# A change to a kernel

A Trainium2 kernel in Tile for eight cores. Each change is traced through the code before it is run; then its result is given, and at the end why.

## The inputs

From the reference program:

~~~python
kernel_name = 'mk_vit_tower_d1_tok_img768_r4_be7ed4'
~~~

The reference program's inputs, by name, type and shape, before any split over the cores:

~~~text
x: bfloat16 [64, 224, 224, 3]
L0_tok_W: bfloat16 [768, 192]
L0_tok_b: bfloat16 [192]
L0_attn_Wq: bfloat16 [192, 192]
L0_attn_Wk: bfloat16 [192, 192]
L0_attn_Wv: bfloat16 [192, 192]
L0_attn_Wproj: bfloat16 [192, 192]
L0_ffn_Wr: bfloat16 [192, 8]
L0_ffn_w1: bfloat16 [8, 192, 768]
L0_ffn_w3: bfloat16 [8, 192, 768]
L0_ffn_w2: bfloat16 [8, 768, 192]
L0_ffn_s1: bfloat16 [192, 768]
L0_ffn_s3: bfloat16 [192, 768]
L0_ffn_s2: bfloat16 [768, 192]
~~~

## The kernel

This version passes the check below.

~~~python
import numpy as np
import concourse.bass as bass
import concourse.tile as tile
from concourse import mybir
from concourse.libnrt import PhysicalAddress, get_dma_mask_from_physical, logical_to_physical_core_id
from concourse.kernels.custom_comms.mesh import tile_mesh_alltoall_device
BF = mybir.dt.bfloat16
F16 = mybir.dt.float16
F32 = mybir.dt.float32
U32 = mybir.dt.uint32
A = mybir.AluOpType
AF = mybir.ActivationFunctionType
AX = mybir.AxisListType
CAPS = [640, 512, 512, 448, 448, 448, 448, 384]
NTL = [-(-c // 128) for c in CAPS]
BASES = [128 * sum(NTL[:r]) for r in range(8)]
NT = sum(NTL)
NL = 64
CAPACITY = 3920.0
ERF_MIN = -1.0 + 3 * 2.0**-24
GROUPS = [list(range(8))]
T = 98
def input_shard_spec():
    return {"x": (("core_a", "core_b", "hbm"), None, None, None)}
def _consts():
    half = 8
    freq = 1.0 / 10000.0 ** (np.arange(half) / half)
    ang = np.arange(196)[None, :] * freq[:, None]
    cos, sin = np.cos(ang), np.sin(ang)
    tab = np.zeros((128, 196), np.float32)
    for p in range(128):
        i = p % 32
        if i < 16:
            tab[p] = 0.5 * cos[i // 2]
        else:
            i -= 16
            tab[p] = 0.5 * sin[i // 2] * (-1.0 if i % 2 == 0 else 1.0)
    dup = np.zeros((128, 128), np.float32)
    for k in range(128):
        for m in range(128):
            if k // 32 == m // 32 and k % 16 == m % 16:
                dup[k, m] = 1.0
    tri = np.triu(np.ones((128, 128), np.float32), 1)
    ones = np.ones((128, 128), np.float32)
    iota = np.tile(np.arange(128, dtype=np.float32)[None], (128, 1))
    c16 = np.concatenate([tab, dup, tri, ones, iota], 1)
    tokid = np.zeros((128, 16), np.float32)
    for t in range(16):
        tokid[:, t] = t // 2 * 196 + 2 * np.arange(128) + t % 2 + 1
    seg = np.ones((128, 8, 16), np.float32)
    seg[:, :, 0] = 0
    steps = np.zeros((128, 12, 3), np.float32)
    for i in range(12):
        steps[:, i, :] = 1.5 / 4 ** (i + 1) * np.arange(1, 4)
    io8 = np.tile(np.arange(8, dtype=np.float32)[None], (128, 1))
    bas = np.tile(np.array(BASES, np.float32)[None], (128, 1))
    cap = np.tile(np.array(CAPS, np.float32)[None], (128, 1))
    seg2 = np.ones((128, 128), np.float32)
    c32 = np.concatenate([seg.reshape(128, 128), steps.reshape(128, 36), io8, bas, cap, tokid, ones[:, :128], tri], 1)
    return c16, c32
def kernel(tc, ins, outs):
    nc = tc.nc
    V, S, G, PE = nc.vector, nc.scalar, nc.gpsimd, nc.tensor
    x = ins["x"]
    out = outs[0]
    c16np, c32np = _consts()
    c16d = nc.inline_tensor(c16np, name="c16tab")
    c32d = nc.inline_tensor(c32np, name="c32tab")
    with (
        tc.tile_pool(name="const", bufs=1) as cp,
        tc.tile_pool(name="wts", bufs=1) as wp,
        tc.tile_pool(name="act", bufs=1) as ap,
        tc.tile_pool(name="ovl", bufs=1) as op,
        tc.tile_pool(name="ovw", bufs=1) as ow,
        tc.tile_pool(name="work", bufs=2) as wk,
        tc.tile_pool(name="ps", bufs=2, space=bass.MemoryType.PSUM) as pp,
        tc.tile_pool(name="dr", bufs=1, space=bass.MemoryType.DRAM) as dp,
    ):
        def ps_sc(dt=F32):
            return pp.tile([128, 2, 512], F32, name="sc", tag="sc")
        def ps_mm(shape, dt=F32):
            return pp.tile(shape, dt, name="mm", tag="mm", bufs=3)
        def ps_py(shape):
            return pp.tile(shape, F32, name="py", tag="py", bufs=1)
        zb = cp.tile([128, 512], BF, name="zb")
        V.memset(zb[:], 0.0)
        fil = pp.tile([128, 512], F32, name="py", tag="py", bufs=1)
        for _ in range(10):
            PE.matmul(fil[:], lhsT=zb[:, 0:128], rhs=zb[:], start=True, stop=True)
        idf = cp.tile([128, 128], F16, name="idf")
        idb = cp.tile([128, 128], BF, name="idb")
        for idt in (idb, idf):
            G.memset(idt[:], 0.0)
            G.affine_select(
                idt[:], idt[:], pattern=[[-1, 128]], compare_op=A.not_equal, fill=1.0, base=0, channel_multiplier=1
            )
        c16 = cp.tile([128, 196 + 128 * 4], F16, name="c16")
        G.dma_start(c16[:], c16d[:, :])
        c32 = cp.tile([128, c32np.shape[1]], F32, name="c32")
        tab = c16[:, 0:196]
        dup = c16[:, 196:324]
        trih = c16[:, 324:452]
        onesh = c16[:, 452:580]
        ioth = c16[:, 580:708]
        seg = c32[:, 0:128]
        steps = c32[:, 128:164].rearrange("p (i j) -> p i j", j=3)
        io8 = c32[:, 164:172]
        basr = c32[:, 172:180]
        capr = c32[:, 180:188]
        tokid = c32[:, 188:204]
        ones32 = c32[:, 204:332]
        xt = op.tile([112, 8, 1344], BF, name="xt", offset=0)
        xv = x[:, :, :, :].rearrange("n (p a) w c -> n a p (w c)", a=2)
        def load_image(n):
            for a in range(2):
                nc.sync.dma_start(
                    xt[:, n, :].rearrange("p (w a f) -> p a w f", a=2, w=14)[:, a], xv[n, a].rearrange("p (w f) -> p w f", w=14)
                )
        load_image(0)
        Wt = wp.tile([96, 8, 192], BF, name="Wt")
        nc.sync.dma_start(Wt[:], ins["L0_tok_W"][:, :].rearrange("(k p) e -> p k e", p=96))
        bt = wp.tile([96, 192], BF, name="bt")
        V.memset(bt[:], 0.0)
        nc.sync.dma_start(bt[0:1, :], ins["L0_tok_b"][:].rearrange("(a e) -> a e", a=1))
        wl = wp.tile([96, 4, 2, 192], BF, name="wl")
        for i, nm in enumerate(["Wq", "Wk", "Wv", "Wproj"]):
            nc.sync.dma_start(wl[:, i], ins["L0_attn_" + nm][:, :].rearrange("(a p) e -> p a e", p=96))
        for n in range(1, 8):
            load_image(n)
        wra = wp.tile([128, 8], BF, name="wra")
        wrb = wp.tile([128, 8], BF, name="wrb")
        V.memset(wrb[:], 0.0)
        nc.sync.dma_start(wra[:], ins["L0_ffn_Wr"][0:128, :])
        nc.sync.dma_start(wrb[0:64, :], ins["L0_ffn_Wr"][128:192, :])
        nc.sync.dma_start(c32[:], c32d[:, :])
        def ffn_tiles(nm, base=None):
            def mk(sfx, shape, off):
                if base is None:
                    return wp.tile(shape, BF, name=nm + sfx)
                return ow.tile(shape, BF, name=nm + sfx, offset=base + off)
            return (
                mk("a1", [128, 768], 0),
                mk("a3", [128, 768], 1536),
                mk("b", [128, 768], 3072),
                mk("w2", [128, 6, 192], 4608),
            )
        def ffn_load(t, w1, w3, w2, eng):
            return [
                eng.dma_start(t[0][:], w1[0:128, :]),
                eng.dma_start(t[1][:], w3[0:128, :]),
                eng.dma_start(t[2][0:64, :], w1[128:192, :]),
                eng.dma_start(t[2][64:128, :], w3[128:192, :]),
                eng.dma_start(t[3][:], w2.rearrange("(k p) e -> p k e", p=128)),
            ]
        sh = ffn_tiles("sh")
        ffn_load(sh, ins["L0_ffn_s1"][:, :], ins["L0_ffn_s3"][:, :], ins["L0_ffn_s2"][:, :], nc.sync)
        ob = cp.tile([96, 128], BF, name="ob")
        V.memset(ob[:], 0.0)
        V.memset(ob[0:1, :], 1.0)
        mhalf = cp.tile([T, 2], F32, name="mhalf")
        V.memset(mhalf[:], -0.5)
        Kz = [ow.tile([128, 4, 3, 196], F16, name="Kz%d" % b, offset=4704 * b) for b in range(3)]
        for b in range(3):
            V.memset(Kz[b][:], 0.0)
        iox = cp.tile([T, 128, 32], F16, name="iox")
        G.tensor_copy(iox[:], ioth[:T].unsqueeze(2).to_broadcast([T, 128, 32]))
        x1b = [cp.tile([T, 2, 256], F16, name="x1b%d" % b) for b in range(2)]
        yfb = [cp.tile([T, 2, 256], F16, name="yfb%d" % b) for b in range(2)]
        for b in range(2):
            V.memset(x1b[b][:, :, 192:256], 0.0)
            V.memset(yfb[b][:, :, 192:256], 0.0)
        WqkA = wp.tile([128, 2, 384], BF, name="WqkA")
        WqkB = wp.tile([128, 2, 384], BF, name="WqkB")
        WvT = wp.tile([128, 2, 192], BF, name="WvT")
        WpT = wp.tile([128, 2, 192], BF, name="WpT")
        V.memset(WqkB[:], 0.0)
        V.memset(WvT[64:128, 1, :], 0.0)
        V.memset(WpT[64:128, 1, :], 0.0)
        def stage_prep():
            for i in range(4):
                tp = ps_mm([128, 2, 192], BF)
                for a in range(2):
                    PE.transpose(tp[:, 0, a * 96 : a * 96 + 96], wl[:, i, a, 0:128], idb[:96, :96])
                    PE.transpose(tp[0:64, 1, a * 96 : a * 96 + 96], wl[:, i, a, 128:192], idb[:96, :96])
                if i >= 2:
                    wT = WvT if i == 2 else WpT
                    V.tensor_copy(wT[:, 0], tp[:, 0])
                    V.tensor_copy(wT[0:64, 1], tp[0:64, 1])
                else:
                    cpy = V.tensor_copy if i == 0 else S.copy
                    for c in range(2):
                        hi = 128 if c == 0 else 64
                        dst = (WqkA if c == 0 else WqkB)[0:hi, i, :].rearrange("p (h i) -> p h i", i=32)
                        src = tp[0:hi, c, :].rearrange("p (h i) -> p h i", i=16)
                        cpy(dst[:, :, 0:16], src)
                        cpy(dst[:, :, 16:32:2], src[:, :, 1::2])
                        cpy(dst[:, :, 17:32:2], src[:, :, 0::2])
                yield
        h = ap.tile([T, 16, 192], F32, name="h")
        QU = op.tile([128, 2, 3, 1568], F16, name="QU", offset=21504)
        Ve = ap.tile([T, 16, 12, 17], F16, name="Ve")
        X2T = ap.tile([128, 2, 1568], F16, name="X2T")
        lg = ap.tile([T, 16, 8], F32, name="lg")
        X2d = dp.tile([1568, 256], F16, name="X2d")
        Yd = dp.tile([3136, 192], BF, name="Yd")
        V.memset(Ve[:, :, :, 16], 1.0)
        def ln_stats(n):
            st = wk.tile([T, 2, 6], F32, name="st")
            mv = wk.tile([T, 2, 2], F32, name="mv", bufs=3)
            rs = wk.tile([T, 2], F32, name="rs", bufs=3)
            for t in range(2):
                V.bn_stats(st[:, t, :], h[:, 2 * n + t, :])
            for t in range(2):
                V.bn_aggr(mv[:, t, :], st[:, t, :])
            V.tensor_scalar(rs[:], mv[:, :, 1], 1e-5, None, A.add)
            G.tensor_tensor(rs[:], rs[:], mhalf[:], A.pow)
            return mv, rs
        def transpose_in(src, dst, eng):
            tp = ps_mm([128, 2, 2, T], F16)
            for t in range(2):
                PE.transpose(tp[:, 0, t, :], src[:, t, 0:128], idf[:T, :T])
                PE.transpose(tp[:, 1, t, :], src[:, t, 128:256], idf[:T, :T])
            eng(dst, tp[:])
        mx = ap.tile([T, 16, 8], F32, name="mx")
        mi = ap.tile([T, 16, 8], U32, name="mi")
        def stage_embed(n):
            XT = wk.tile([96, 8, 14, 14], BF, name="XT")
            for hf in range(2):
                tp = ps_mm([96, 7, 112], BF)
                for j in range(7):
                    PE.transpose(tp[:, j, :], xt[:, n, (hf * 7 + j) * 96 : (hf * 7 + j) * 96 + 96], idb[:112, :112])
                dst = XT[:, :, :, hf * 7 : hf * 7 + 7].rearrange("p r h w -> p w h r")
                src = tp[:].rearrange("p w (h r) -> p w h r", r=8)
                if hf == 0:
                    V.tensor_copy(dst, src)
                else:
                    S.copy(dst, src)
                yield
            for t in range(2):
                ps = ps_mm([T, 192])
                for k in range(8):
                    PE.matmul(
                        ps[:],
                        lhsT=XT[:, k].rearrange("p h w -> p (h w)")[:, t::2],
                        rhs=Wt[:, k, :],
                        start=(k == 0),
                        stop=False,
                    )
                PE.matmul(ps[:], lhsT=ob[:, :T], rhs=bt[:], start=False, stop=True)
                S.copy(h[:, 2 * n + t, :], ps[:])
                if t == 0:
                    yield
            yield
            mv, rs = ln_stats(n)
            yield
            yield
            nb = wk.tile([T, 2], F32, name="nb")
            V.scalar_tensor_tensor(nb[:], mv[:, :, 0], -1.0, rs[:], A.mult, A.mult)
            for t in range(2):
                S.activation(
                    x1b[n % 2][:, t, 0:192], h[:, 2 * n + t, :], AF.Identity, bias=nb[:, t : t + 1], scale=rs[:, t : t + 1]
                )
            yield
        def stage_qkv(n):
            ts = slice(n * 196, n * 196 + 196)
            X1T = wk.tile([128, 2, 196], F16, name="X1T", bufs=2)
            transpose_in(x1b[n % 2], X1T[:].rearrange("p c (s t) -> p c t s", t=2), S.copy)
            yield
            for m in range(3):
                ps = ps_mm([128, 2, 196])
                for i in range(2):
                    for c, W in enumerate((WqkA, WqkB)):
                        PE.matmul(
                            ps[:, i, :],
                            lhsT=W[:, i, m * 128 : m * 128 + 128], rhs=X1T[:, c, :], start=(c == 0), stop=(c == 1),
                        )
                V.tensor_tensor(QU[:, :, m, ts], ps[:], tab.unsqueeze(1).to_broadcast([128, 2, 196]), A.mult)
                yield
            Kr = wk.tile([128, 3, 196], F16, name="Kr")
            for m0, nm in ((0, 2), (2, 1)):
                ps = ps_mm([128, nm, 196])
                PE.matmul(ps[:], lhsT=dup, rhs=QU[:, 1, m0 : m0 + nm, ts], start=True, stop=True)
                S.copy(Kr[:, m0 : m0 + nm, :], ps[:])
            for j in range(4):
                r = slice(32 * j, 32 * j + 32)
                nc.sync.dma_start(Kz[n % 3][r, j], Kr[r])
            yield
            ps = ps_mm([T, 2, 192])
            for t in range(2):
                tk = slice(t * T, t * T + T)
                for c in range(2):
                    PE.matmul(ps[:, t, :], lhsT=X1T[:, c, tk], rhs=WvT[:, c, :], start=(c == 0), stop=(c == 1))
            S.copy(Ve[:, 2 * n : 2 * n + 2, :, 0:16], ps[:].rearrange("p t (h i) -> p t h i", i=16))
            yield
        wts = {}
        ers = {}
        def do_weight(n, a):
            wt = wk.tile([T, 2, 3, T], BF, name="wt", bufs=4)
            wts[n, a] = wt
            V.tensor_scalar(wt[:].rearrange("p i b s -> p i (b s)"), ers.pop((n, a))[:], ERF_MIN, 1.0, A.max, A.add)
            G.affine_select(
                wt[:, :, 0::2, :],
                wt[:, :, 0::2, :],
                pattern=[[0, 2], [0, 2], [1, T]],
                compare_op=A.is_ge,
                fill=0.0,
                base=0,
                channel_multiplier=-1,
            )
        def do_score(n, a):
            ts = slice(n * 196, n * 196 + 196)
            t1 = slice(n * 196 + T, n * 196 + 196)
            sc = ps_sc()
            for i in range(2):
                PE.matmul(sc[:, i, 294:512], lhsT=zb[:, 0:128], rhs=zb[:, 0:218], start=True, stop=True)
            for i in range(2):
                m, j = (2 * a + i) // 4, (2 * a + i) % 4
                PE.matmul(sc[:T, i, 0:196], lhsT=Kz[n % 3][:, j, m, 0:T], rhs=QU[:, 0, m, ts], start=True, stop=True)
                PE.matmul(sc[:T, i, 196:294], lhsT=Kz[n % 3][:, j, m, T:196], rhs=QU[:, 0, m, t1], start=True, stop=True)
            er = wk.tile([T, 2, 294], F32, name="er", bufs=3)
            ers[n, a] = er
            S.activation(er[:], sc[:T, :, 0:294], AF.Erf)
        def do_av(n, a):
            if a == 0:
                pys[n] = pp.tile([T, 2, 12, 17], F32, name="py", tag="py", bufs=1)
            psy = pys[n]
            wt = wts.pop((n, a))
            for i in range(2):
                hd = 2 * a + i
                PE.matmul(psy[:, 0, hd, :], lhsT=wt[:, i, 0, :], rhs=Ve[:, 2 * n, hd, :], start=True, stop=True)
                PE.matmul(psy[:, 1, hd, :], lhsT=wt[:, i, 1, :], rhs=Ve[:, 2 * n, hd, :], start=True, stop=False)
                PE.matmul(psy[:, 1, hd, :], lhsT=wt[:, i, 2, :], rhs=Ve[:, 2 * n + 1, hd, :], start=False, stop=True)
        def do_norm(n):
            psy = pys.pop(n)
            rc = wk.tile([T, 2, 12], F32, name="rc")
            V.tensor_scalar(rc[:], psy[:, :, :, 16], 1e-6, None, A.max)
            V.reciprocal(rc[:], rc[:])
            V.tensor_tensor(
                yfb[n % 2][:, :, 0:192].rearrange("p t (h i) -> p t h i", i=16),
                psy[:, :, :, 0:16],
                rc[:].unsqueeze(3).to_broadcast([T, 2, 12, 16]),
                A.mult,
            )
        def stage_out(n):
            yT = wk.tile([128, 2, 196], F16, name="yT")
            transpose_in(yfb[n % 2], yT[:].rearrange("p c (t s) -> p c t s", t=2), S.copy)
            yield
            ps = ps_mm([T, 2, 192])
            for t in range(2):
                for c in range(2):
                    PE.matmul(ps[:, t, :], lhsT=yT[:, c, t::2], rhs=WpT[:, c, :], start=(c == 0), stop=(c == 1))
            V.tensor_tensor(h[:, 2 * n : 2 * n + 2, :], h[:, 2 * n : 2 * n + 2, :], ps[:], A.add)
            yield
            mv, rs = ln_stats(n)
            yield
            yield
            x2 = wk.tile([T, 2, 256], F16, name="x2")
            for t in range(2):
                V.tensor_scalar(
                    x2[:, t, 0:192], h[:, 2 * n + t, :], mv[:, t, 0:1], rs[:, t : t + 1], A.subtract, A.mult
                )
            V.tensor_copy(x2[:, :, 192:256], x2[:, :, 128:192])
            nc.sync.dma_start(X2d[n * 196 : n * 196 + 196, :].rearrange("(p t) f -> p t f", t=2), x2[:])
            yield
            yield
            transpose_in(x2, X2T[:, :, n * 196 : n * 196 + 196].rearrange("p c (t s) -> p c t s", t=2), S.copy)
            yield
            ps = ps_mm([T, 2, 8])
            for t in range(2):
                tk = slice(n * 196 + t * T, n * 196 + t * T + T)
                PE.matmul(ps[:, t, :], lhsT=X2T[:, 0, tk], rhs=wra[:], start=True, stop=False)
                PE.matmul(ps[:, t, :], lhsT=X2T[:, 1, tk], rhs=wrb[:], start=False, stop=True)
            V.tensor_copy(lg[:, 2 * n : 2 * n + 2, :], ps[:])
            for t in (2 * n, 2 * n + 1):
                V.max(mx[:, t, :], lg[:, t, :])
                V.max_index(mi[:, t, :], mx[:, t, :], lg[:, t, :])
            yield
        pys = {}
        A0 = [0, 3, 6, 10, 16, 22, 28, 34]
        C0 = [16 + 6 * n for n in range(8)]
        gens = {}
        def step(key):
            g = gens.get(key)
            if g is not None:
                try:
                    next(g)
                except StopIteration:
                    del gens[key]
        ENG = {mybir.EngineType.PE, mybir.EngineType.Activation, mybir.EngineType.DVE, mybir.EngineType.Pool}
        if True:
            gens["prep"] = stage_prep()
            for s in range(C0[7] + 21):
                for n in range(8):
                    k = s - A0[n]
                    if k == 0:
                        gens["a", n] = stage_embed(n)
                    if k == 8:
                        gens["b", n] = stage_qkv(n)
                    if s == C0[n] + 11:
                        gens["d", n] = stage_out(n)
                for n in range(8):
                    c = s - C0[n]
                    if 1 <= c < 7:
                        do_weight(n, c - 1)
                for n in range(8):
                    c = s - C0[n]
                    if 0 <= c < 6:
                        do_score(n, c)
                for key in sorted(gens, key=lambda q: q[1] if q != "prep" else 99):
                    step(key)
                for n in range(8):
                    c = s - C0[n]
                    if 3 <= c < 9:
                        do_av(n, c - 3)
                    if c == 9:
                        do_norm(n)
                if 1 <= s < C0[0]:
                    PE.matmul(fil[:], lhsT=zb[:, 0:128], rhs=zb[:], start=True, stop=True)
            assert not gens, list(gens)
        mif = ap.tile([T, 16, 2], F32, name="mif")
        V.tensor_copy(mif[:], mi[:, :, 0:2])
        wgt = ap.tile([T, 16, 2], F32, name="wgt")
        dl = ap.tile([T, 16, 2], F32, name="dl")
        V.tensor_tensor(dl[:, :, 0], mx[:, :, 0], mx[:, :, 1], A.subtract)
        V.tensor_tensor(dl[:, :, 1], mx[:, :, 1], mx[:, :, 0], A.subtract)
        S.activation(wgt[:], dl[:], AF.Sigmoid)
        oh = ap.tile([T, 2, 8, 16], F32, name="oh")
        for k in range(2):
            V.tensor_tensor(
                oh[:, k],
                mif[:, :, k].unsqueeze(1).to_broadcast([T, 8, 16]),
                io8[:T].unsqueeze(2).to_broadcast([T, 8, 16]),
                A.is_equal,
            )
        As = ap.tile([T, 8, 16], F32, name="As")
        V.tensor_tensor(As[:], oh[:, 0], oh[:, 1], A.add)
        scs = ap.tile([128, 8, 16], F32, name="scs")
        scr = ap.tile([128, 8, 16], F32, name="scr")
        tm = ap.tile([T, 2, 8, 16], F32, name="tm")
        V.memset(scs[:], -1.0)
        for k in range(2):
            V.tensor_tensor(tm[:, k], oh[:, k], wgt[:, :, k].unsqueeze(1).to_broadcast([T, 8, 16]), A.mult)
        V.tensor_tensor(tm[:, 0], tm[:, 0], tm[:, 1], A.add)
        V.scalar_tensor_tensor(scs[:T], As[:], -1.0, tm[:, 0], A.add, A.add)
        tile_mesh_alltoall_device(tc, scr[:], scs[:], replica_groups=GROUPS)
        Si = ap.tile([T, 8, 16], F32, name="Si")
        V.tensor_tensor_scan(
            Si[:].rearrange("p e t -> p (e t)"), seg[:T], As[:].rearrange("p e t -> p (e t)"), 0.0, A.mult, A.add
        )
        Sh = ap.tile([T, 3, 128], F16, name="Sh")
        V.tensor_tensor(Sh[:, 0, :], Si[:].rearrange("p e t -> p (e t)"), As[:].rearrange("p e t -> p (e t)"), A.subtract)
        V.tensor_copy(Sh[:, 1, :], As[:].rearrange("p e t -> p (e t)"))
        V.tensor_copy(Sh[:, 2, 0:8], Si[:, :, 15])
        psr = ps_py([T, 136])
        PE.matmul(psr[:, 0:128], lhsT=onesh[:T, :T], rhs=Sh[:, 0, :], start=True, stop=False)
        PE.matmul(psr[:, 0:128], lhsT=trih[:T, :T], rhs=Sh[:, 1, :], start=False, stop=True)
        PE.matmul(psr[:, 128:136], lhsT=onesh[:T, :T], rhs=Sh[:, 2, 0:8], start=True, stop=True)
        rk = ap.tile([T, 136], F32, name="rk")
        V.tensor_copy(rk[:], psr[:])
        rank = rk[:, 0:128].rearrange("p (e t) -> p e t", e=8)
        ne = rk[:, 128:136]
        key = ap.tile([T, 3, 8], F32, name="key")
        ei = ap.tile([T, 8], U32, name="ei")
        V.max(key[:, 1], ne)
        V.max_index(ei[:], key[:, 1], ne)
        V.tensor_copy(key[:, 2], ei[:])
        eid = ap.tile([T, 8], mybir.dt.int32, name="eid")
        V.tensor_copy(eid[:], ei[:])
        er8 = ap.tile([T, 3, 8, 8], F32, name="er8")
        V.tensor_tensor(
            er8[:, 0],
            key[:, 2].unsqueeze(1).to_broadcast([T, 8, 8]),
            io8[:T].unsqueeze(2).to_broadcast([T, 8, 8]),
            A.is_equal,
        )
        V.tensor_tensor(er8[:, 1], er8[:, 0], basr[:T].unsqueeze(1).to_broadcast([T, 8, 8]), A.mult)
        V.tensor_tensor(er8[:, 2], er8[:, 0], capr[:T].unsqueeze(1).to_broadcast([T, 8, 8]), A.mult)
        bc = ap.tile([T, 2, 8], F32, name="bc")
        V.tensor_reduce(bc[:], er8[:, 1:3], AX.X, A.add)
        ov = ap.tile([T, 6, 8], F32, name="ov")
        V.tensor_tensor(ov[:, 0], ne, bc[:, 1], A.subtract)
        V.tensor_scalar(ov[:, 1], ov[:, 0], 0.0, 127.0, A.max, A.add)
        ovi = ap.tile([T, 8], mybir.dt.int32, name="ovi")
        V.tensor_copy(ovi[:], ov[:, 1])
        V.tensor_scalar(ovi[:], ovi[:], 7, 7, A.logical_shift_right, A.logical_shift_left)
        V.tensor_copy(ov[:, 1], ovi[:])
        V.tensor_tensor_scan(ov[:, 3], ones32[:T, 0:8], ov[:, 1], 0.0, A.mult, A.add)
        V.tensor_tensor(ov[:, 4], ov[:, 3], ov[:, 1], A.subtract)
        V.scalar_tensor_tensor(ov[:, 4], ov[:, 4], float(NT * 128), bc[:, 0], A.add, A.subtract)
        V.tensor_tensor(ov[:, 4], ov[:, 4], bc[:, 1], A.subtract)
        ovn = ap.tile([T, 8], mybir.dt.int32, name="ovn")
        V.tensor_copy(ovn[:], ov[:, 3])
        V.tensor_scalar(ovn[:], ovn[:], 7, None, A.logical_shift_right)
        pos = ap.tile([T, 8, 16], F32, name="pos")
        t8 = lambda a: a.unsqueeze(2).to_broadcast([T, 8, 16])
        V.tensor_tensor(pos[:], rank, t8(bc[:, 1]), A.is_ge)
        V.tensor_tensor(pos[:], pos[:], t8(ov[:, 4]), A.mult)
        V.tensor_tensor(pos[:], pos[:], rank, A.add)
        V.tensor_tensor(pos[:], pos[:], t8(bc[:, 0]), A.add)
        pk = ap.tile([T, 2, 16], F32, name="pk")
        for k in range(2):
            V.tensor_tensor(tm[:, k], oh[:, k], pos[:], A.mult)
            V.tensor_reduce(pk[:, k], tm[:, k].rearrange("p e t -> p t e"), AX.X, A.add)
        lo = ap.tile([T, 3, 2, 16], mybir.dt.int32, name="lo")
        loh = ap.tile([T, 2, 2, 16], F16, name="loh")
        V.tensor_copy(lo[:, 2], pk[:])
        V.tensor_scalar(lo[:, 0], lo[:, 2], 127, None, A.bitwise_and)
        V.tensor_scalar(lo[:, 1], lo[:, 2], 7, None, A.logical_shift_right)
        V.tensor_copy(loh[:], lo[:, 0:2])
        tokh = ap.tile([T, 2, 16], F16, name="tokh")
        V.tensor_copy(tokh[:], tokid[:T].unsqueeze(1).to_broadcast([T, 2, 16]))
        lof = loh[:].rearrange("p a k t -> p a (k t)")
        gix = ap.tile([128, 32], U32, name="gix")
        six = ap.tile([128, 32], U32, name="six")
        def make_list(first, n, gix, six):
            OL = op.tile([T, 128, 32], F16, name="OL", offset=21504)
            OR = op.tile([T, 2, 32, 32], F16, name="OR", offset=29696)
            V.tensor_tensor(OL[:], iox[:], lof[:, 0].unsqueeze(1).to_broadcast([T, 128, 32]), A.is_equal)
            V.tensor_tensor(
                OR[:, 1, 0:n], iox[:, first : first + n], lof[:, 1].unsqueeze(1).to_broadcast([T, n, 32]), A.is_equal
            )
            V.tensor_tensor(
                OR[:, 0, 0:n],
                OR[:, 1, 0:n],
                tokh[:].rearrange("p k t -> p (k t)").unsqueeze(1).to_broadcast([T, n, 32]),
                A.mult,
            )
            psl = ps_py([128, 2, 32])
            for t in range(16):
                PE.matmul(psl[:, :, 0:n], lhsT=OL[:, :, 16 + t], rhs=OR[:, :, 0:n, 16 + t], start=(t == 0), stop=False)
            for t in range(16):
                PE.matmul(psl[:, 0, 0:n], lhsT=OL[:, :, t], rhs=OR[:, 0, 0:n, t], start=False, stop=(t == 15))
            L = ap.tile([128, 2, 32], F32, name="L")
            V.tensor_copy(L[:, :, 0:n], psl[:, :, 0:n])
            inv = ap.tile([128, 32], F32, name="inv")
            V.tensor_scalar(gix[:, 0:n], L[:, 0, 0:n], -1.0, 0.0, A.add, A.max)
            V.tensor_scalar(inv[:, 0:n], L[:, 0, 0:n], 0.0, 1048576.0, A.is_equal, A.mult)
            V.scalar_tensor_tensor(inv[:, 0:n], L[:, 0, 0:n], 2.0, inv[:, 0:n], A.mult, A.add)
            V.scalar_tensor_tensor(six[:, 0:n], inv[:, 0:n], -2.0, L[:, 1, 0:n], A.add, A.add)
        make_list(0, NT, gix, six)
        def expert_load(t, reg):
            w1 = ins["L0_ffn_w1"][bass.ds(reg, 1), :, :].rearrange("a p f -> (a p) f")
            w3 = ins["L0_ffn_w3"][bass.ds(reg, 1), :, :].rearrange("a p f -> (a p) f")
            w2 = ins["L0_ffn_w2"][bass.ds(reg, 1), :, :].rearrange("a p f -> (a p) f")
            return ffn_load(t, w1, w3, w2, nc.sync)
        ew = []
        for r in range(8):
            t = ffn_tiles("e%d" % r, 6912 * r)
            ew.append(t)
        def load_rank(r, after):
            for d in expert_load(ew[r], nc.sync.value_load(eid[0:1, r : r + 1], min_val=0, max_val=7)):
                if after is not None:
                    tc.add_manual_dep(
                        d.ins,
                        after.ins.name,
                        mybir.DependencyInfo(mybir.DependencyClass.Sync, mybir.DependencyReason.DATA),
                        reason="leave the DMA engines to the gathers",
                    )
        load_rank(0, None)
        load_rank(1, None)
        downs, gathers = [], []
        def ffn_up(w, XaT, N, hT, act_up=False):
            for m in range(6):
                if gathers:
                    gathers.pop(0)()
                ms = slice(m * 128, m * 128 + 128)
                sc = ps_sc()
                PE.matmul(sc[:, 0, 0:N], lhsT=w[0][:, ms], rhs=XaT[:, 0], start=True, stop=False)
                PE.matmul(sc[:, 1, 0:N], lhsT=w[1][:, ms], rhs=XaT[:, 0], start=True, stop=False)
                PE.matmul(sc[:, 0, 0:N], lhsT=w[2][0:64, ms], rhs=XaT[0:64, 1], start=False, stop=True)
                PE.matmul(sc[:, 1, 0:N], lhsT=w[2][64:128, ms], rhs=XaT[64:128, 1], start=False, stop=True)
                sg = wk.tile([128, 512], BF, name="sg", bufs=3)
                act = S.activation(sg[:, 0:N], sc[:, 0, 0:N], AF.Silu)
                if m == 0:
                    first_act = act
                if act_up:
                    su = wk.tile([128, 392], BF, name="su", bufs=3)
                    S.copy(su[:, 0:N], sc[:, 1, 0:N])
                    G.tensor_tensor(hT[:, m, 0:N], sg[:, 0:N], su[:, 0:N], A.mult)
                else:
                    V.tensor_tensor(hT[:, m, 0:N], sg[:, 0:N], sc[:, 1, 0:N], A.mult)
                if downs:
                    downs.pop(0)()
            return first_act
        def shared_down(hT, c, g):
            ps = ps_mm([T, 2, 192])
            for t in range(2):
                for k in range(6):
                    s0 = (2 * g + t) * T
                    PE.matmul(ps[:, t, :], lhsT=hT[:, k, s0 : s0 + T], rhs=sh[3][:, k, :], start=(k == 0), stop=(k == 5))
            i0 = 4 * c + 2 * g
            V.tensor_tensor(h[:, i0 : i0 + 2, :], h[:, i0 : i0 + 2, :], ps[:], A.add)
        scatters = []
        def gather(XgT, j, rows, idx):
            Xg = wk.tile([128, 256], F16, name="Xg", bufs=4)
            G.indirect_dma_start(
                out=Xg[:rows, :],
                out_offset=None,
                in_=X2d[:, :],
                in_offset=bass.IndirectOffsetOnAxis(ap=idx[:rows], axis=0),
            )
            tp = ps_mm([128, 2, 128], F16)
            PE.transpose(tp[:, 0, 0:rows], Xg[:rows, 0:128], idf[:rows, :rows])
            PE.transpose(tp[:, 1, 0:rows], Xg[:rows, 128:256], idf[:rows, :rows])
            S.copy(XgT[:, :, 128 * j : 128 * j + rows], tp[:, :, 0:rows])
        def down(w, hT, j, rows, idx):
            ps = ps_mm([128, 192])
            for k in range(6):
                PE.matmul(
                    ps[:rows, :], lhsT=hT[:, k, 128 * j : 128 * j + rows], rhs=w[3][:, k, :], start=(k == 0), stop=(k == 5)
                )
            yt = wk.tile([128, 192], BF, name="yt", bufs=4)
            S.copy(yt[:rows, :], ps[:rows, :])
            return G.indirect_dma_start(
                out=Yd[:, :],
                out_offset=bass.IndirectOffsetOnAxis(ap=idx[:rows], axis=0),
                in_=yt[:rows, :],
                in_offset=None,
                bounds_check=3135,
                oob_is_err=False,
            )
        def routed_down(r, hT, j, N, ti):
            sci = down(ew[r], hT, j, min(128, N - 128 * j), six[:, ti : ti + 1])
            tc.declare_no_dep(sci.ins, group="scatter", reason="the lists name every row of Yd at most once")
            tc.add_to_no_dep_group("scatter", sci.ins)
            scatters.append(sci)
        def start_gathers(r):
            XgT = op.tile([128, 2, 640], F16, name="XgT", offset=12288, bufs=2)
            for j in range(NTL[r]):
                ti = BASES[r] // 128 + j
                rows = min(128, CAPS[r] - 128 * j)
                gathers.append(lambda j=j, rows=rows, ti=ti: gather(XgT, j, rows, gix[:, ti : ti + 1]))
            return XgT
        for c in range(4):
            hT = op.tile([128, 6, 512], BF, name="hT", offset=0, bufs=2)
            if c == 3:
                XgT = start_gathers(0)
            ffn_up(sh, X2T[:, :, c * 392 : c * 392 + 392], 392, hT, act_up=True)
            for g in range(2):
                downs.append(lambda hT=hT, c=c, g=g: shared_down(hT, c, g))
        D = scr[:].rearrange("p s t -> p (s t)")
        lt = ap.tile([128, 1], F32, name="lt")
        V.memset(lt[:], -0.5)
        cd = ap.tile([128, 4], F32, name="cd")
        cn = ap.tile([128, 4], F32, name="cn")
        jk = ap.tile([128, 128], F32, name="jk")
        jk3 = ap.tile([128, 4], F32, name="jk3")
        ns = ap.tile([128, 1], F32, name="ns")
        for i in range(12):
            V.tensor_scalar(cd[:, 0:3], steps[:, i, :], lt[:], None, A.add)
            for j in range(3):
                V.tensor_scalar(jk[:], D, cd[:, j : j + 1], 0.0, A.is_ge, A.add, accum_out=cn[:, j : j + 1])
            ps = ps_py([128, 4])
            PE.matmul(ps[:, 0:3], lhsT=ones32, rhs=cn[:, 0:3], start=True, stop=True)
            V.tensor_scalar(jk3[:, 0:3], ps[:, 0:3], CAPACITY, 0.0, A.is_ge, A.add, accum_out=ns[:])
            V.scalar_tensor_tensor(lt[:], ns[:], float(1.5 / 4 ** (i + 1)), lt[:], A.mult, A.add)
        hi = ap.tile([128, 1], F32, name="hi")
        V.tensor_scalar(hi[:], lt[:], float(1.5 / 4**12), None, A.add)
        kg = ap.tile([128, 3, 128], F32, name="kg")
        V.tensor_scalar(kg[:, 0], D, hi[:], 0.0, A.is_ge, A.add, accum_out=cn[:, 3:4])
        V.tensor_scalar(kg[:, 1], D, lt[:], None, A.is_ge)
        V.tensor_tensor(kg[:, 1], kg[:, 1], kg[:, 0], A.subtract)
        tie = kg[:, 1].rearrange("p (c t) -> p c t", t=2)
        t2 = ap.tile([128, 2, 64], F32, name="t2")
        V.tensor_tensor(t2[:, 0], tie[:, :, 0], tie[:, :, 1], A.add)
        V.tensor_tensor_scan(t2[:, 1], ones32[:, 0:64], t2[:, 0], 0.0, A.mult, A.add)
        V.tensor_tensor(t2[:, 1], t2[:, 1], t2[:, 0], A.subtract)
        tieh = ap.tile([128, 2, 64], F16, name="tieh")
        V.tensor_copy(tieh[:], t2[:])
        ps = ps_py([128, 72])
        PE.matmul(ps[:, 0:64], lhsT=onesh, rhs=tieh[:, 1], start=True, stop=False)
        PE.matmul(ps[:, 0:64], lhsT=trih, rhs=tieh[:, 0], start=False, stop=True)
        PE.matmul(ps[:, 64:65], lhsT=ones32, rhs=cn[:, 3:4], start=True, stop=True)
        tr = ap.tile([128, 72], F32, name="tr")
        V.tensor_copy(tr[:, 0:65], ps[:, 0:65])
        V.tensor_scalar(tr[:, 0:64], tr[:, 0:64], tr[:, 64:65], None, A.add)
        ah = kg[:, 2].rearrange("p (c t) -> p c t", t=2)
        V.tensor_copy(ah[:, :, 0], tr[:, 0:64])
        V.tensor_tensor(ah[:, :, 1], tr[:, 0:64], tie[:, :, 0], A.add)
        V.tensor_scalar(kg[:, 2], kg[:, 2], CAPACITY, None, A.is_lt)
        V.tensor_tensor(kg[:, 2], kg[:, 2], kg[:, 1], A.mult)
        kp = ap.tile([128, 8, 16], F32, name="kp")
        kr = ap.tile([128, 8, 16], F32, name="kr")
        V.tensor_tensor(kp[:].rearrange("p s t -> p (s t)"), kg[:, 2], kg[:, 0], A.add)
        tile_mesh_alltoall_device(tc, kr[:], kp[:], replica_groups=GROUPS)
        for r in range(8):
            while gathers:
                gathers.pop(0)()
            cur = XgT
            chunks = [(0, CAPS[r])] if CAPS[r] <= 512 else [(0, 384), (384, CAPS[r] - 384)]
            for ci, (c0, N) in enumerate(chunks):
                hT = op.tile([128, 6, 512], BF, name="hT", offset=0, bufs=2)
                if ci == len(chunks) - 1 and r < 7:
                    XgT = start_gathers(r + 1)
                act = ffn_up(ew[r], cur[:, :, c0 : c0 + N], N, hT)
                if ci == 0 and r < 6:
                    load_rank(r + 2, act)
                for j in range(-(-N // 128)):
                    ti = (BASES[r] + c0) // 128 + j
                    downs.append(lambda r=r, hT=hT, j=j, N=N, ti=ti: routed_down(r, hT, j, N, ti))
        while downs:
            downs.pop(0)()
        nov = nc.values_load(ovn[0:1, 7:8], min_val=0, max_val=32)
        with tc.If(nov > 0):
            gix2 = ap.tile([128, 32], U32, name="gix2")
            six2 = ap.tile([128, 32], U32, name="six2")
            make_list(NT, 32, gix2, six2)
            ovf = ap.tile([T, 8], F32, name="ovf")
            V.tensor_copy(ovf[:], ovn[:])
            ovc = ap.tile([T, 32, 8], F32, name="ovc")
            V.tensor_tensor(
                ovc[:],
                ovf[:].unsqueeze(1).to_broadcast([T, 32, 8]),
                ioth[:T, 0:32].unsqueeze(2).to_broadcast([T, 32, 8]),
                A.is_le,
            )
            ovs = ap.tile([T, 32], F32, name="ovs")
            V.tensor_reduce(ovs[:], ovc[:], AX.X, A.add)
            ove = ap.tile([T, 32], mybir.dt.int32, name="ove")
            V.tensor_scalar(ove[:], ovs[:], 7.0, None, A.min)
            with tc.For_i(0, nov) as i:
                reg = nc.sync.value_load(ove[0:1, bass.ds(i, 1)], min_val=0, max_val=7)
                expert_load(sh, reg)
                gc = wk.tile([128, 2], U32, name="gc")
                V.tensor_copy(gc[:, 0:1], gix2[:, bass.ds(i, 1)])
                V.tensor_copy(gc[:, 1:2], six2[:, bass.ds(i, 1)])
                XgT = op.tile([128, 2, 640], F16, name="XgT", offset=12288, bufs=2)
                gather(XgT, 0, 128, gc[:, 0:1])
                hT = op.tile([128, 6, 512], BF, name="hT", offset=0, bufs=2)
                ffn_up(sh, XgT[:, :, 0:128], 128, hT)
                down(sh, hT, 0, 128, gc[:, 1:2])
        wf = ap.tile([T, 16, 2], F32, name="wf")
        for k in range(2):
            V.tensor_tensor(tm[:, k], oh[:, k], kr[:T], A.mult)
            V.tensor_reduce(wf[:, :, k], tm[:, k].rearrange("p e t -> p t e"), AX.X, A.add)
        V.tensor_tensor(wf[:], wf[:], wgt[:], A.mult)
        o = op.tile([T, 16, 192], BF, name="o", offset=33792)
        Yl = op.tile([T, 16, 2, 192], BF, name="Yl", offset=21504)
        for q in range(4):
            n2 = slice(2 * q, 2 * q + 2)
            ld = (nc.sync if q % 2 == 0 else S).dma_start(
                Yl[:].rearrange("p (n t) k f -> p n (t k) f", t=2)[:, n2], Yd[:, :].rearrange("(n p j) f -> p n j f", p=T, j=4)[:, n2]
            )
            for sci in scatters:
                tc.add_manual_dep(
                    ld.ins,
                    sci.ins.name,
                    mybir.DependencyInfo(mybir.DependencyClass.Sync, mybir.DependencyReason.DATA),
                    reason="reads all rows of Yd",
                )
        land = ow.tile([T, 7, 16, 192], BF, name="land", offset=0)
        NP = 8
        TP = 16 // NP
        for q in range(NP):
            for t in range(q * TP, q * TP + TP):
                V.scalar_tensor_tensor(h[:, t, :], Yl[:, t, 0, :], wf[:, t, 0:1], h[:, t, :], A.mult, A.add)
                V.scalar_tensor_tensor(o[:, t, :], Yl[:, t, 1, :], wf[:, t, 1:2], h[:, t, :], A.mult, A.add)
        ov_out = out[:, :, :].rearrange("(r n) (p t) f -> n p r (t f)", r=8, t=2)
        with tc.collective(replica_groups=GROUPS, shared_outs=[land[:]], sems=NP) as cc:
            cc.wait_entry_barrier(synchronizes=[land[:]])
            for arm in tc.SwitchCoreId([mybir.EngineType.Pool, mybir.EngineType.SP], n=256):
                lg0 = arm.logical - arm.logical % 8
                phys = [logical_to_physical_core_id(lg0 + k, arm.node_id_4, trn_type="TRN2") for k in range(8)]
                masks = [get_dma_mask_from_physical(phys[k], phys[0]) for k in range(8)]
                me = arm.logical % 8
                if me:
                    to = PhysicalAddress.from_phys(phys[0])
                    for q in range(NP):
                        ts = slice(q * TP, q * TP + TP)
                        cc.remote_dma(
                            land[:, me - 1, ts, :],
                            o[:, ts, :],
                            remote_sem=cc.sems[q],
                            pid=to.pnc,
                            routing_id=to.rid,
                            dma_engine_mask=masks[me],
                        )
                else:
                    total = sum(bin(m).count("1") for m in masks[1:])
                    for q in range(NP):
                        ts = slice(q * TP, q * TP + TP)
                        for n in range(q * TP // 2, q * TP // 2 + TP // 2):
                            nc.sync.dma_start(ov_out[n][:, 0], o[:, 2 * n : 2 * n + 2, :].rearrange("p t f -> p (t f)"))
                        cc.wait_inc(cc.sems[q], total, acquire=[land[:, :, ts, :]])
                        for n in range(q * TP // 2, q * TP // 2 + TP // 2):
                            nc.sync.dma_start(
                                ov_out[n][:, 1:8], land[:, :, 2 * n : 2 * n + 2, :].rearrange("p r t f -> p r (t f)")
                            )
~~~

## The check

Each version is built for the chip and then run in the instruction-level simulator with its race detector on. The run must end, and the outputs must be finite and agree with the reference within bounds. A version can fail by a data race, a semaphore race, a deadlock, NaN or inf, wrong values, a read of memory that it has not written, or a refusal by the build. The simulator fills memory that was never written with NaN and refuses most reads of bytes that still belong to an earlier tile. Tile gives a tile its slot at its first write; tiles of one tag take their slots in the order in which the code first writes them, while other ready work may be reordered; a deadlock over slots is found when the kernel is built.

## Change 1, to the kernel above

~~~diff
--- before.py
+++ after.py
@@ -11,7 +11,7 @@
 A = mybir.AluOpType
 AF = mybir.ActivationFunctionType
 AX = mybir.AxisListType
-CAPS = [640, 512, 512, 448, 448, 448, 448, 384]
+CAPS = [640, 512, 496, 448, 416, 400, 368, 352]
 NTL = [-(-c // 128) for c in CAPS]
 BASES = [128 * sum(NTL[:r]) for r in range(8)]
 NT = sum(NTL)
@@ -55,8 +55,8 @@
     io8 = np.tile(np.arange(8, dtype=np.float32)[None], (128, 1))
     bas = np.tile(np.array(BASES, np.float32)[None], (128, 1))
     cap = np.tile(np.array(CAPS, np.float32)[None], (128, 1))
-    seg2 = np.ones((128, 128), np.float32)
-    c32 = np.concatenate([seg.reshape(128, 128), steps.reshape(128, 36), io8, bas, cap, tokid, ones[:, :128], tri], 1)
+    capf = np.floor(cap / 128) * 128
+    c32 = np.concatenate([seg.reshape(128, 128), steps.reshape(128, 36), io8, bas, cap, capf, tokid, ones], 1)
     return c16, c32
 def kernel(tc, ins, outs):
     nc = tc.nc
@@ -85,7 +85,7 @@
         zb = cp.tile([128, 512], BF, name="zb")
         V.memset(zb[:], 0.0)
         fil = pp.tile([128, 512], F32, name="py", tag="py", bufs=1)
-        for _ in range(10):
+        for _ in range(8):
             PE.matmul(fil[:], lhsT=zb[:, 0:128], rhs=zb[:], start=True, stop=True)
         idf = cp.tile([128, 128], F16, name="idf")
         idb = cp.tile([128, 128], BF, name="idb")
@@ -107,8 +107,9 @@
         io8 = c32[:, 164:172]
         basr = c32[:, 172:180]
         capr = c32[:, 180:188]
-        tokid = c32[:, 188:204]
-        ones32 = c32[:, 204:332]
+        cafr = c32[:, 188:196]
+        tokid = c32[:, 196:212]
+        ones32 = c32[:, 212:340]
         xt = op.tile([112, 8, 1344], BF, name="xt", offset=0)
         xv = x[:, :, :, :].rearrange("n (p a) w c -> n a p (w c)", a=2)
         def load_image(n):
@@ -223,6 +224,7 @@
             eng(dst, tp[:])
         mx = ap.tile([T, 16, 8], F32, name="mx")
         mi = ap.tile([T, 16, 8], U32, name="mi")
+        XTs = []
         def stage_embed(n):
             XT = wk.tile([96, 8, 14, 14], BF, name="XT")
             for hf in range(2):
@@ -236,6 +238,7 @@
                 else:
                     S.copy(dst, src)
                 yield
+            XTs[:] = [XT]
             for t in range(2):
                 ps = ps_mm([T, 192])
                 for k in range(8):
@@ -414,8 +417,14 @@
                         do_av(n, c - 3)
                     if c == 9:
                         do_norm(n)
-                if 1 <= s < C0[0]:
-                    PE.matmul(fil[:], lhsT=zb[:, 0:128], rhs=zb[:], start=True, stop=True)
+                if 2 <= s < C0[0] and XTs:
+                    PE.matmul(
+                        fil[:, 0:392],
+                        lhsT=zb[0:96, 0:128],
+                        rhs=XTs[-1][:, 0:2].rearrange("p k h w -> p (k h w)"),
+                        start=True,
+                        stop=True,
+                    )
             assert not gens, list(gens)
         mif = ap.tile([T, 16, 2], F32, name="mif")
         V.tensor_copy(mif[:], mi[:, :, 0:2])
@@ -459,6 +468,23 @@
         V.tensor_copy(rk[:], psr[:])
         rank = rk[:, 0:128].rearrange("p (e t) -> p e t", e=8)
         ne = rk[:, 128:136]
+        pk = ap.tile([T, 2, 2, 16], F32, name="pk")
+        lo = ap.tile([T, 2, 2, 16], mybir.dt.int32, name="lo")
+        loh = ap.tile([T, 2, 2, 16], F16, name="loh")
+        OL = op.tile([T, 128, 32], F16, name="OL", offset=21504)
+        for k in range(2):
+            V.tensor_tensor(tm[:, k], oh[:, k], rank, A.mult)
+            V.tensor_reduce(pk[:, 0, k], tm[:, k].rearrange("p e t -> p t e"), AX.X, A.add)
+        V.tensor_copy(lo[:, 0], pk[:, 0])
+        V.tensor_scalar(lo[:, 0], lo[:, 0], 127, None, A.bitwise_and)
+        V.tensor_copy(loh[:, 0], lo[:, 0])
+        def make_low(OL):
+            V.tensor_tensor(
+                OL[:],
+                iox[:],
+                loh[:, 0].rearrange("p k t -> p (k t)").unsqueeze(1).to_broadcast([T, 128, 32]),
+                A.is_equal,
+            )
         key = ap.tile([T, 3, 8], F32, name="key")
         ei = ap.tile([T, 8], U32, name="ei")
         V.max(key[:, 1], ne)
@@ -466,7 +492,7 @@
         V.tensor_copy(key[:, 2], ei[:])
         eid = ap.tile([T, 8], mybir.dt.int32, name="eid")
         V.tensor_copy(eid[:], ei[:])
-        er8 = ap.tile([T, 3, 8, 8], F32, name="er8")
+        er8 = ap.tile([T, 4, 8, 8], F32, name="er8")
         V.tensor_tensor(
             er8[:, 0],
             key[:, 2].unsqueeze(1).to_broadcast([T, 8, 8]),
@@ -475,11 +501,15 @@
         )
         V.tensor_tensor(er8[:, 1], er8[:, 0], basr[:T].unsqueeze(1).to_broadcast([T, 8, 8]), A.mult)
         V.tensor_tensor(er8[:, 2], er8[:, 0], capr[:T].unsqueeze(1).to_broadcast([T, 8, 8]), A.mult)
-        bc = ap.tile([T, 2, 8], F32, name="bc")
-        V.tensor_reduce(bc[:], er8[:, 1:3], AX.X, A.add)
+        V.tensor_tensor(er8[:, 3], er8[:, 0], cafr[:T].unsqueeze(1).to_broadcast([T, 8, 8]), A.mult)
+        bc = ap.tile([T, 3, 8], F32, name="bc")
+        V.tensor_reduce(bc[:], er8[:, 1:4], AX.X, A.add)
+        make_low(OL)
         ov = ap.tile([T, 6, 8], F32, name="ov")
-        V.tensor_tensor(ov[:, 0], ne, bc[:, 1], A.subtract)
-        V.tensor_scalar(ov[:, 1], ov[:, 0], 0.0, 127.0, A.max, A.add)
+        V.tensor_tensor(ov[:, 0], ne, bc[:, 1], A.is_gt)
+        V.tensor_tensor(ov[:, 2], ne, bc[:, 2], A.subtract)
+        V.tensor_tensor(ov[:, 1], ov[:, 0], ov[:, 2], A.mult)
+        V.tensor_scalar(ov[:, 1], ov[:, 1], 127.0, None, A.add)
         ovi = ap.tile([T, 8], mybir.dt.int32, name="ovi")
         V.tensor_copy(ovi[:], ov[:, 1])
         V.tensor_scalar(ovi[:], ovi[:], 7, 7, A.logical_shift_right, A.logical_shift_left)
@@ -487,7 +517,7 @@
         V.tensor_tensor_scan(ov[:, 3], ones32[:T, 0:8], ov[:, 1], 0.0, A.mult, A.add)
         V.tensor_tensor(ov[:, 4], ov[:, 3], ov[:, 1], A.subtract)
         V.scalar_tensor_tensor(ov[:, 4], ov[:, 4], float(NT * 128), bc[:, 0], A.add, A.subtract)
-        V.tensor_tensor(ov[:, 4], ov[:, 4], bc[:, 1], A.subtract)
+        V.tensor_tensor(ov[:, 4], ov[:, 4], bc[:, 2], A.subtract)
         ovn = ap.tile([T, 8], mybir.dt.int32, name="ovn")
         V.tensor_copy(ovn[:], ov[:, 3])
         V.tensor_scalar(ovn[:], ovn[:], 7, None, A.logical_shift_right)
@@ -497,25 +527,19 @@
         V.tensor_tensor(pos[:], pos[:], t8(ov[:, 4]), A.mult)
         V.tensor_tensor(pos[:], pos[:], rank, A.add)
         V.tensor_tensor(pos[:], pos[:], t8(bc[:, 0]), A.add)
-        pk = ap.tile([T, 2, 16], F32, name="pk")
         for k in range(2):
             V.tensor_tensor(tm[:, k], oh[:, k], pos[:], A.mult)
-            V.tensor_reduce(pk[:, k], tm[:, k].rearrange("p e t -> p t e"), AX.X, A.add)
-        lo = ap.tile([T, 3, 2, 16], mybir.dt.int32, name="lo")
-        loh = ap.tile([T, 2, 2, 16], F16, name="loh")
-        V.tensor_copy(lo[:, 2], pk[:])
-        V.tensor_scalar(lo[:, 0], lo[:, 2], 127, None, A.bitwise_and)
-        V.tensor_scalar(lo[:, 1], lo[:, 2], 7, None, A.logical_shift_right)
-        V.tensor_copy(loh[:], lo[:, 0:2])
+            V.tensor_reduce(pk[:, 1, k], tm[:, k].rearrange("p e t -> p t e"), AX.X, A.add)
+        V.tensor_copy(lo[:, 1], pk[:, 1])
+        V.tensor_scalar(lo[:, 1], lo[:, 1], 7, None, A.logical_shift_right)
+        V.tensor_copy(loh[:, 1], lo[:, 1])
         tokh = ap.tile([T, 2, 16], F16, name="tokh")
         V.tensor_copy(tokh[:], tokid[:T].unsqueeze(1).to_broadcast([T, 2, 16]))
         lof = loh[:].rearrange("p a k t -> p a (k t)")
         gix = ap.tile([128, 32], U32, name="gix")
         six = ap.tile([128, 32], U32, name="six")
-        def make_list(first, n, gix, six):
-            OL = op.tile([T, 128, 32], F16, name="OL", offset=21504)
+        def make_list(first, n, gix, six, OL):
             OR = op.tile([T, 2, 32, 32], F16, name="OR", offset=29696)
-            V.tensor_tensor(OL[:], iox[:], lof[:, 0].unsqueeze(1).to_broadcast([T, 128, 32]), A.is_equal)
             V.tensor_tensor(
                 OR[:, 1, 0:n], iox[:, first : first + n], lof[:, 1].unsqueeze(1).to_broadcast([T, n, 32]), A.is_equal
             )
@@ -537,7 +561,7 @@
             V.tensor_scalar(inv[:, 0:n], L[:, 0, 0:n], 0.0, 1048576.0, A.is_equal, A.mult)
             V.scalar_tensor_tensor(inv[:, 0:n], L[:, 0, 0:n], 2.0, inv[:, 0:n], A.mult, A.add)
             V.scalar_tensor_tensor(six[:, 0:n], inv[:, 0:n], -2.0, L[:, 1, 0:n], A.add, A.add)
-        make_list(0, NT, gix, six)
+        make_list(0, NT, gix, six, OL)
         def expert_load(t, reg):
             w1 = ins["L0_ffn_w1"][bass.ds(reg, 1), :, :].rearrange("a p f -> (a p) f")
             w3 = ins["L0_ffn_w3"][bass.ds(reg, 1), :, :].rearrange("a p f -> (a p) f")
@@ -635,7 +659,7 @@
             hT = op.tile([128, 6, 512], BF, name="hT", offset=0, bufs=2)
             if c == 3:
                 XgT = start_gathers(0)
-            ffn_up(sh, X2T[:, :, c * 392 : c * 392 + 392], 392, hT, act_up=True)
+            ffn_up(sh, X2T[:, :, c * 392 : c * 392 + 392], 392, hT, act_up=(c >= 2))
             for g in range(2):
                 downs.append(lambda hT=hT, c=c, g=g: shared_down(hT, c, g))
         D = scr[:].rearrange("p s t -> p (s t)")
@@ -704,7 +728,9 @@
         with tc.If(nov > 0):
             gix2 = ap.tile([128, 32], U32, name="gix2")
             six2 = ap.tile([128, 32], U32, name="six2")
-            make_list(NT, 32, gix2, six2)
+            OL2 = op.tile([T, 128, 32], F16, name="OL", offset=21504)
+            make_low(OL2)
+            make_list(NT, 32, gix2, six2, OL2)
             ovf = ap.tile([T, 8], F32, name="ovf")
             V.tensor_copy(ovf[:], ovn[:])
             ovc = ap.tile([T, 32, 8], F32, name="ovc")
~~~

### Trace

1. Hunks in order.
 - `CAPS` changes, so `NTL`, `BASES` and `NT` change.
 - `_consts` drops `seg2` and the fp32 `tri` columns and adds `capf`; the c32 slices move (`cafr`, `tokid`, `ones32`).
 - Warm-up matmuls go from 10 to 8.
 - `XTs` records the latest `XT`; the filler matmul reads it and writes `fil[:, 0:392]` (tag `py`).
 - `pk`, `lo`, `loh` and `OL` move earlier; `make_low` writes `OL` from `rank`.
 - `er8` and `bc` grow by one row; `ov` uses `is_gt` and `capf`.
 - `make_list` takes `OL`; the `If` block makes `OL2`.
 - `act_up` becomes `(c >= 2)`.

2. Capacities. 640, 512, 496, 448, 416, 400, 368, 352 give NTL 5, 4, 4, 4, 4, 4, 3, 3, so NT = 31. BASES are 0, 640, 1152, 1664, 2176, 2688, 3200, 3584, and the end is 3968 = 31·128. The last `ti` is 3584/128 + 2 = 30, within the columns `gix[:, 0:31]` that are written. The list in the `If` covers iota 31 to 62, below 128.

3. c32 layout. Widths 128, 36, 8, 8, 8, 8, 16 and 128 start at 0, 128, 164, 172, 180, 188, 196 and 212, ending at 340. Every slice matches: `cafr` 188:196, `tokid` 196:212, `ones32` 212:340. `cap / 128` stays float32, so the table keeps its dtype. The `trih` and `onesh` views come from c16, which is untouched. Closed.

4. Filler: who writes the bytes that `XTs[-1][:, 0:2]` reads? `stage_embed` writes w 0:7 on its first step and 7:14 on its second, each over all r and h; `XTs[:] = [XT]` runs on the third step. For n = 0 that is s = 2, before the filler in the same step. So all of XT0 is written, and in code order before the read.

5. Does the filler read an XT whose slot has moved on? `XT` has two slots. XT0 is read at s = 2 to 4; XT1 replaces it at s = 5; XT2, which reuses XT0's slot, is first written at s = 6. XT2 replaces XT1 as the source at s = 8, and XT3 takes XT1's slot at s = 10. XT3 becomes the source at s = 12, last filler s = 15; XT4 takes XT2's slot at s = 16, when the filler has stopped. No stale read, and no cycle over slots.

6. Filler operands: `lhsT=zb[0:96, 0:128]` and an rhs of 96 partitions by 2·14·14 = 392 contiguous bf16 elements agree in K; 392 fp32 fit one 2 KiB bank. `fil` is never read, and the first `do_av` that takes tag `py` comes at s = 19, after the last filler at s = 15. Only TensorE touches the bank meanwhile.

7. Is the low index right when taken from `rank` alone? Non-overflow slots have pos = rank + base, base a multiple of 128. Overflow slots have pos = rank + base + (excl + NT·128 − base − capf). The sum excl is rounded to 128 and `capf` is 640, 512, 384, 384, 384, 384, 256, 256. So pos & 127 equals rank & 127 in both cases, and the high part comes from pos as before.

8. Overflow tiles. With ne ≤ cap, `ov[:, 0]` is 0, the product is 0, and 127 shifts to 0 tiles. With cap 496 and ne = 500: 500 − 384 = 116, plus 127 = 243, rounds to 128: one tile. Ranks 496 to 499 land at 112 to 115 in it; slots 0 to 111 stay empty, and their `six` values exceed 3135, so `bounds_check` with `oob_is_err=False` drops them. For ne = 600 the difference 216 gives two tiles, ranks to 599 reach offset 215. All fit. Both tests turn at the same place: rank ≥ cap exists exactly when ne > cap.

9. Axes: `er8[:, 3]` multiplies the [expert, rank] one-hot by `cafr` along the last axis, and the reduce of `er8[:, 1:4]` fills `bc` [T, 3, 8]. `bc[:, 2]` is thus the floor per expert. It is written before the `ov` lines read it, and `ov[:, 2]` is written before the product.

10. Moved tiles. `rk` is copied from PSUM before `tensor_tensor(tm[:, k], oh[:, k], rank, ...)`. `pk[:, 0]`, `lo[:, 0]` and `loh[:, 0]` are written before `make_low`; index 1 of each is filled after `pos`, before `make_list` uses `lof[:, 1]`. Rank is below 1568, and 0 to 127 is exact in fp16. The bitwise op has int32 in and out on VectorE. Reusing `tm` is a tracked reuse of one tile on one engine.

11. `OL` over other tiles. It takes 128·32·2 = 8192 bytes from 21504 to 29696; `OR` begins at 29696 and `hT`/`XgT` end at 12288 + 2·2560 = 17408. `QU`, which shared the range, has its last reads in the score matmuls, before `As`. The first write in `make_low` therefore follows QU's release, and nothing else claims the range before the list matmuls. `OL2` has its first write inside the `If`, after the last read of `OL`; `Yl` comes after the block. `make_low(OL2)` rereads `loh`, which still stands.

12. The list at n = 31: `psl[:, :, 0:31]` is two runs of 31 in one bank. The first matmul has `start=True`; the second chain adds on row 0, whose columns the first chain wrote. `L`, `inv`, `gix` and `six` are all cut at 0:n. In the `If`, n is 32 and `L` is rewritten first. Closed.

13. Partial tiles: last rows are 128, 128, 112, 64, 32, 16, 112, 96. `Xg[:rows]`, `idf[:rows, :rows]` and `XgT[..., 128*j : 128*j + rows]` fill exactly `CAPS[r]` columns, which is what `cur[:, :, c0 : c0 + N]` reads. The transpose counts are even, so the paired 2-byte PSUM writes the Trainium skill describes in "PSUM — Partial Sum Buffer" leave no odd half-word. Slots past a capacity hold no token, as rank < cap there.

14. `act_up=(c >= 2)`: chunks 0 and 1 use `V.tensor_tensor` with `sg` from SBUF and one PSUM input, within VectorE's limit of one PSUM tensor. `su` is still [128, 392] and is written only for N = 392. Dependencies are tracked; slot order of `sc`, `sg`, `hT` does not change. At most five gathers and four downs are queued per six-step chunk.

15. Space: c32 shrinks by 480 bytes; `er8` grows by 256, `bc` by 32, `pk` by 128, and `lo` shrinks by 128. The total falls.

16. Forecast: the riskiest new access is the filler's read of a rotating `XT`; `XTs[:] = [XT]` after the second half is written, with the A0 spacing, closes it. The remaining doubt is that smaller capacities may send the run into the `If` block, whose index arithmetic holds in step 8. No fault is found.

Verdict before the run: it passes the check (chance of passing: 87 in 100).

### Result

The version passed the check.

## Why change 1 passed

A near version read memory that it had not written, or went out of bounds:

~~~text
concourse.bass_interp.WorkerFailure: Worker process crashed during simulation: 1 (exit code 1), 2 (exit code 1), 3 (exit code 1), 4 (exit code 1), 5 (exit code 1), 6 (exit code 1), 7 (exit code 1), 8 (exit code 1)
Worker 1 raised RuntimeError: Attempt to read data for sbuf tensor XT_292 (id: 43) accessed memory that's partially uninitialized
(The other workers' errors are in this exception's `raised`, and on stderr.)
~~~

From that version to this one:

~~~diff
--- before.py
+++ after.py
@@ -12,5 +12,5 @@
 AF = mybir.ActivationFunctionType
 AX = mybir.AxisListType
-CAPS = [640, 512, 512, 448, 448, 448, 448, 384]
+CAPS = [640, 512, 496, 448, 416, 400, 368, 352]
 NTL = [-(-c // 128) for c in CAPS]
 BASES = [128 * sum(NTL[:r]) for r in range(8)]
@@ -228,5 +228,4 @@
         def stage_embed(n):
             XT = wk.tile([96, 8, 14, 14], BF, name="XT")
-            XTs[:] = [XT]
             for hf in range(2):
                 tp = ps_mm([96, 7, 112], BF)
@@ -240,4 +239,5 @@
                     S.copy(dst, src)
                 yield
+            XTs[:] = [XT]
             for t in range(2):
                 ps = ps_mm([T, 192])
@@ -359,6 +359,6 @@
             yield
             x2 = wk.tile([T, 2, 256], F16, name="x2")
-            for t, eng in ((0, G), (1, V)):
-                eng.tensor_scalar(
+            for t in range(2):
+                V.tensor_scalar(
                     x2[:, t, 0:192], h[:, 2 * n + t, :], mv[:, t, 0:1], rs[:, t : t + 1], A.subtract, A.mult
                 )
@@ -660,5 +660,5 @@
             if c == 3:
                 XgT = start_gathers(0)
-            ffn_up(sh, X2T[:, :, c * 392 : c * 392 + 392], 392, hT, act_up=True)
+            ffn_up(sh, X2T[:, :, c * 392 : c * 392 + 392], 392, hT, act_up=(c >= 2))
             for g in range(2):
                 downs.append(lambda hT=hT, c=c, g=g: shared_down(hT, c, g))
~~~

The change passes because the filler never reads an `XT` that is only half written. Each of the first two embed steps writes one half of the last axis: `XT[:, :, :, hf * 7 : hf * 7 + 7]`. The filler reads `XTs[-1][:, 0:2]`, which covers all 14 columns. In this version `XTs[:] = [XT]` stands after the loop over `hf`, so image n becomes the source at s = A0[n] + 2, when both halves are written: s = 2, 5, 8, 12. Until then the filler keeps the previous tile.

In the near version the same line stands directly under `XT = wk.tile(...)`. Image 0 is still safe there, since the filler starts at s = 2. Image 1 starts at s = 3: its first half is written, `XTs` already names it, and the filler of that same trip reads columns 7 to 13. The message names `XT_292` as "partially uninitialized". It gives no image number, so image 1 at s = 3 is the likely read.

The early tile is not given up too soon either. XT2, which takes XT0's slot, is first written at s = 6, after XT0's last filler read at s = 4; XT4 starts at s = 16, after the last filler at s = 15.

The rule, a version can fail by a read of memory that it has not written, comes from the statement of the check, and the message shows such a read refused.

On a chip. No chip run of this version is shown, and a pass in the simulator leaves that open.

The trace in hindsight. The forecast was right. Step 4 decided it: it places `XTs[:] = [XT]` on the third embed step, after both halves. Step 5 adds the slot turns, and its trip numbers (5, 6, 8, 10, 12, 16) recount correctly from `A0` and `C0[0] = 16`.

The tile counts, bases, `capf` values, overflow examples and byte sums also recount. The pass settles the filler's reads and the new capacities for the inputs used. It does not show whether the `tc.If(nov > 0)` block was entered, so step 8's overflow arithmetic may still be not run.

To carry over. When a filler or other extra instruction borrows a tile that staged generators fill over several trips, find the trip on which the reference is published and check, for the second tile as well as the first, that every byte read has been written by then.
